# A change to a kernel

A Trainium2 kernel in raw Bass. Each change is traced through the code before it is run; then its result is given, and at the end why.

## The inputs

The reference program's inputs, by name, type and shape:

~~~text
L0_attn_x: float32 [4, 1024, 128]
L0_attn_log_A_real: float32 [128, 64]
L0_attn_A_imag: float32 [128, 64]
L0_attn_C_re: float32 [128, 64]
L0_attn_C_im: float32 [128, 64]
L0_attn_log_dt: float32 [128]
L0_attn_D: float32 [128]
L0_attn_ln_w: float32 [128]
L0_attn_ln_b: float32 [128]
L0_ffn_Wg: float32 [8, 128]
L0_ffn_W1: float32 [8, 341, 128]
L0_ffn_W2: float32 [8, 341, 128]
L0_ffn_W3: float32 [8, 128, 341]
L1_attn_W_query: float32 [128, 128]
L1_attn_W_key: float32 [128, 128]
L1_attn_W_value: float32 [128, 128]
L1_ffn_Wg: float32 [128, 8]
L1_ffn_bg: float32 [8]
L1_ffn_Wt: float32 [128, 1]
L1_ffn_bt: float32 [1]
L1_ffn_W1: float32 [8, 128, 512]
L1_ffn_b1: float32 [8, 512]
L1_ffn_W2: float32 [8, 512, 128]
L1_ffn_b2: float32 [8, 128]
~~~

## The kernel

This version passes the check below. Parts that the changes do not touch are left out, as marked.

~~~python
import math
from contextlib import ExitStack
import numpy as np
import concourse.bass as bass
from concourse import mybir
F32 = mybir.dt.float32
F32R = mybir.dt.float32r
ALU = mybir.AluOpType
ACT = mybir.ActivationFunctionType
AX = mybir.AxisListType
B, L, H = 4, 1024, 128
N = 64
P = 128
G = L // P
W = B * P
E = 8
# ... lines 17 to 22 left out
T = G * B
NC = (2 * B * L - E) // W + E
WA, WC = 2 * HID0, 2 * HID0 + J0 * P
assert NC % 2 == 1
GW = 10
# ... lines 28 to 30 left out
LO = 32
LAGS = 2 * LO
# ... lines 33 to 35 left out
C = 512
CT = C // P
M = C // P
# ... lines 39 to 48 left out
        self.sem, self.n = sem, 0
    def mark(self, instruction):
        instruction.then_inc(self.sem, 1)
        self.n += 1
        return self.n
def program(nc, x, state_params, log_dt, skip, ln_w, ln_b, wg0, w0, lag_row,
            dft_fwd, dft_inv, wqkv, wg1, gate_bias, w1_1, b1, w2_1, b2, out):
    ctx = ExitStack()
    with ctx:
        def sb(name, shape, dt=F32):
            return ctx.enter_context(nc.sbuf_tensor(name, shape, dt))
        def sem(name):
            return ctx.enter_context(nc.semaphore(name))
        kernel_dram = nc.dram_tensor("kernel_dram", (H, LO, LO), F32).ap()
        gates_dram = nc.dram_tensor("gates_dram", (T, E, P), F32).ap()
        x_slots = nc.dram_tensor("x_slots", (NC * W, H), F32).ap()
        y_slots = nc.dram_tensor("y_slots", (NC * W, H), F32).ap()
        WCOLS = 2 * E * HID1 + 3 * P + GW + 6
        w_hi = sb("w_hi", [P, WCOLS], F32R)
        w_lo = sb("w_lo", [P, WCOLS], F32R)
        xn = sb("xn", [P, G, W])
        acc = sb("acc", [P, G, W])
        gate2 = sb("gate2", [P, 2, T])
        slot = sb("slot", [P, 2, T], mybir.dt.int32)
# ... lines 73 to 88 stand in the diff
        b1_sb = sb("b1_sb", [P, E * J1])
        b2_sb = sb("b2_sb", [P, E])
        mid = sb("mid", [P, 6, 2 * B])
        mid_mv = sb("mid_mv", [P, 2, B, 2])
# ... lines 93 to 98 stand in the diff
        zeros = tmp("zeros", [P, W])
        before = tmp("before", [P, P])
# ... lines 101 to 108 left out
        kc = tmp("kc", [P, 2, 7, CH, LAGS])
# ... lines 110 to 122 left out
        hid_lo = tmp("hid_lo", [P, J0, W], F32R)
        yo = tmp("yo", [P, 2, 4, P])
        phase.close()
        phase = ExitStack()
        fwd = tmp("fwd", [P, CT, 2, C])
        prod = tmp("prod", [P, 8, W])
        inv = tmp("inv", [P, M, 2, C])
        z = tmp("z", [P, M, 2, 2, W])
# ... lines 131 to 136 stand in the diff
        phase = ExitStack()
        xt1_hi = tmp("xt1_hi", [P, G, W], F32R)
# ... lines 139 to 151 stand in the diff
        hid1 = tmp("hid1", [P, 4, W])
        hid1_hi = tmp("hid1_hi", [P, 4, W], F32R)
# ... lines 154 to 162 left out
        ps = ctx.enter_context(nc.psum_tensor("ps", [P, 8, W], F32))
# ... lines 164 to 210 left out
        second_in = [sem(f"second_in{g}") for g in range(G)]
        kernel_in = sem("kernel_in")
# ... lines 213 to 218 stand in the diff
        k_t_copied = sem("k_t_copied")
        khat_mm = sem("khat_mm")
# ... lines 221 to 229 left out
        skip_done = sem("skip_done")
# ... lines 231 to 242 left out
        xt1_hi_done = sem("xt1_hi_done")
        xt1_lo_done = sem("xt1_lo_done")
        logits1_done = sem("logits1_done")
        logits1_read = sem("logits1_read")
        gates_out = sem("gates_out")
        gate_exp_done = sem("gate_exp_done")
        gate_soft = sem("gate_soft")
        gates1_done = sem("gates1_done")
        gates1_turned = sem("gates1_turned")
        gates1_copied = sem("gates1_copied")
        qkv_mm = sem("qkv_mm")
        qkv_hi_done = sem("qkv_hi_done")
        qkv_lo_done = sem("qkv_lo_done")
        s_done = sem("s_done")
# ... lines 257 to 262 stand in the diff
        pv_done = sem("pv_done")
        pv_copied = sem("pv_copied")
# ... lines 265 to 277 left out
        row_step = sem("row_step")
# ... lines 279 to 293 left out
        pieces1 = [(wqkv, lambda a: a.rearrange("p (k e) -> p k e", k=3), QKV, 3 * P), (wg1, lambda a: a, GATE1, GW)]
        for e in range(E):
# ... lines 296 to 310 stand in the diff
                sp.dma_start(xn[:, g, :].rearrange("p (b h) -> p b h", b=B),
                             x[:, g * P:(g + 1) * P, :].rearrange("b p h -> p b h")).then_inc(x_in[g], 16)
            sp.dma_start(small[:], state_params).then_inc(small_in, 16)
            for half in range(2):
                sp.dma_start(ks[half * N:(half + 1) * N, 0, :],
                             log_dt[half * HH:(half + 1) * HH].partition_broadcast(N)).then_inc(small_in, 16)
            sp.dma_start(consts[:], lag_row.partition_broadcast(P)).then_inc(small_in, 16)
# ... lines 318 to 320 left out
                         zeros[:].unsqueeze(1).broadcast_to((P, NC, W))).then_inc(zeros_out, 16)
            for n, (src, view, col, cols) in enumerate(pieces1):
# ... lines 323 to 334 stand in the diff
                    heads = half * HH + c * CH
                    sp.dma_start(kernel_dram[heads:heads + CH].rearrange("j m n -> m j n"),
                                 k_out[:, c % 2, half]).then_inc(k_stored[c % 2], 16)
# ... lines 338 to 366 left out
            all_chunks(sp, chunk_loads)
            y_store(NC - 1, 0)
# ... lines 369 to 374 stand in the diff
                    sp.wait_ge(x1_done, g - 1)
# ... lines 376 to 385 stand in the diff
            for e in range(4):
                gate1_load(0, e)
# ... lines 388 to 407 left out
        def _(pool):
            nc.gpsimd.memset(zeros[:], 0.0).then_inc(zeros_done, 1)
            nc.gpsimd.memset(ident[:], 0.0).then_inc(pool_step, 1)
# ... lines 411 to 413 left out
            nc.gpsimd.affine_select(out=ident[:], in_=ident[:], compare_op=ALU.not_equal, fill=1.0, base=0,
                                    pattern=[[-1, P]], channel_multiplier=1).then_inc(ident_done, 1)
            nc.gpsimd.affine_select(out=before[:], in_=before[:], compare_op=ALU.is_gt, fill=0.0, base=0,
                                    pattern=[[1, P]], channel_multiplier=-1).then_inc(ident_done, 1)
            for n, (_, _, col, cols) in enumerate(pieces1):
# ... lines 419 to 426 stand in the diff
            pool.wait_ge(slots_done, 3)
            for t in range(T):
# ... lines 429 to 449 left out
            for t in range(T):
                nc.gpsimd.indirect_dma_start(rows(acc, t), None, y_slots, of_slots(0, t)).then_inc(first_in, 16)
            pool.wait_ge(z_ready, M)
            def second_outputs(g):
# ... lines 454 to 459 stand in the diff
            for_batch = lambda a: a.rearrange("p (b h) -> p b h", b=B)
            def skip_term(g):
                nc.gpsimd.tensor_tensor(for_batch(xn[:, g]), for_batch(xn[:, g]), row(0), ALU.mult).then_inc(skip_done, 1)
            skip_term(0)
            for g in range(G):
# ... lines 465 to 467 left out
                nc.gpsimd.tensor_tensor(for_batch(xs[:, g % 2]), for_batch(xs[:, g % 2]), row(2), ALU.add).then_inc(xb_done, 1)
                if g + 1 < G:
# ... lines 470 to 475 stand in the diff
            w_next = [0]
            def weights(count):
                for n in range(w_next[0], min(w_next[0] + count, len(pieces1))):
                    _, _, col, cols = pieces1[n]
                    act_e.wait_ge(wst1_in[n % 2], 16 * (n // 2 + 1))
                    copy(w_hi[:, col:col + cols], wst1[:, n % 2, 0:cols]).then_inc(w1_hi_done, 1)
                    w_next[0] = n + 1
            act_e.wait_ge(stats_done, 1)
            nc.scalar.activation(rstd[:], mv[:, :, 1], ACT.Sqrt, bias=eps[:]).then_inc(root_done, 1)
            for g in range(G):
                act_e.wait_ge(xt_done, g + 1)
                copy(xt[:, g % 2], ps[:, g % 2]).then_inc(xt_copied, 1)
                weights(1)
            act_e.wait_ge(decay_done, 1)
            nc.scalar.activation(ks[:, 5], ks[:, 4], ACT.Tanh, scale=0.5).then_inc(trig_done, 1)
            nc.scalar.activation(ks[:, 6], ks[:, 4], ACT.Exp).then_inc(trig_done, 1)
            act_e.wait_ge(top2_done, 1)
            nc.scalar.activation(p2, m2, ACT.Exp).then_inc(top2_exp_done, 1)
            act_e.wait_ge(phase_done, 1)
# ... lines 495 to 497 left out
            def k_copy(c):
                for half in range(2):
                    act_e.wait_ge(k_mm_done, 2 * c + half + 1)
                    if c >= 2 and half == 0:
                        act_e.wait_ge(k_stored[c % 2], 32 * (c // 2))
                    copy(k_out[:, c % 2, half], ps[0:LO, 4 + 2 * (c % 2) + half].rearrange("p (a b) -> p a b", a=CH)).then_inc(k_copied, 1)
            for c in range(KC):
                s = c % 2
                act_e.wait_ge(decay_done, c + 2)
                nc.scalar.activation(kc[:, s, 3], kc[:, s, 3], ACT.Exp).then_inc(exp_done, 1)
                act_e.wait_ge(phase_done, c + 2)
                nc.scalar.activation(kc[:, s, 4], kc[:, s, 0], ACT.Sin, scale=TWO_PI).then_inc(sin_done, 1)
                nc.scalar.activation(kc[:, s, 5], kc[:, s, 0], ACT.Sin, scale=TWO_PI / 2).then_inc(sin_done, 1)
                act_e.wait_ge(sin_done, 3 * c + 2)
# ... lines 512 to 515 left out
            def up_high(q, k, s):
                act_e.wait_ge(wraw_in[s], (k + 1) * 16)
                copy(wc[:, s, 0, 0:WA], wraw[:, s, 0:WA]).then_inc(up_hi_done, 1)
            def down_high(q, s):
                if not (isinstance(q, int) and q < 2):
                    act_e.wait_ge(chunk_done, q - 1)
                copy(wc[:, s, 0, WA:WC], wraw[:, s, WA:WC]).then_inc(down_hi_done, 1)
            def input_high(q, s):
                act_e.wait_ge(xct_done, q + 1)
                copy(xct_hi[:, s], ps[:, 6]).then_inc(xct_hi_done, 1)
            def output_half(q, k, s):
                act_e.wait_ge(chunk_done, q + 1)
                act_e.wait_ge(y_stored[s], (k + 1) * 16)
                copy(yo[:, s], y_parts[:, :, 1]).then_inc(y_half_copied, 1)
            def chunk_act(q, k, s):
                for j in range(J0):
                    f, r = width0(j), (s + j) % 2
                    act_e.wait_ge(up_done, q * J0 + j + 1)
# ... lines 534 to 544 left out
            act_e.wait_ge(tables_done, 2 * KC)
            act_e.wait_ge(w1_lo_done, len(pieces1))
# ... lines 547 to 549 left out
            all_chunks(act_e, chunk_act)
            output_half(NC - 1, (NC - 1) // 2, 0)
            act_e.wait_ge(k_t_done, 1)
            for a in range(2):
                copy(k_t[:, 4 * a:4 * a + 4], ps[:, a].rearrange("p (t h) -> p t h", t=4)).then_inc(k_t_copied, 1)
            for m in range(M):
                act_e.wait_ge(khat_mm, m + 1)
                copy(khat[:, m].rearrange("p (c r) h -> p r c h", c=2),
                     ps[:, 4 + m].rearrange("p (r c h) -> p r c h", r=2, c=2)).then_inc(khat_copied, 1)
            def root(i, signal, wait):
                act_e.wait_ge(*wait)
                nc.scalar.activation(mid[:, 2 * i, 0:B], mid_mv[:, i, :, 1], ACT.Sqrt, bias=eps[:]).then_inc(signal, 1)
            def high_part(g):
                act_e.wait_ge(xt1_done, g + 1)
                copy(xt1_hi[:, g], ps[:, 4 + g % 2]).then_inc(xt1_hi_done, 1)
            for g in range(G):
                root(0, root1_done, (mid_stats, g + 1))
                if g >= 1:
# ... lines 568 to 577 stand in the diff
                    copy(turned_dst(pt_hi, n, a), turned_src(a)).then_inc(pt_hi_done, 1)
            def softmax_exp(n):
# ... lines 580 to 611 stand in the diff
                    nc.scalar.activation(hid1[:, u % 4], ps[:, u % 4], ACT.Gelu_apprx_tanh, bias=b1_sb[:, u:u + 1])
                    nc.scalar.activation(hid1_hi[:, u % 4], ps[:, u % 4], ACT.Gelu_apprx_tanh,
                                         bias=b1_sb[:, u:u + 1]).then_inc(hid1_done, 1)
            with act_e.Fori(0, G) as g:
                hidden1(g)
        @block.vector
        def _(dve):
            step = Tally(dve_step)
            need = lambda v: dve.wait_ge(dve_step, v)
            tt, ts, stt = nc.vector.tensor_tensor, nc.vector.tensor_scalar, nc.vector.scalar_tensor_tensor
            mul, add, sub = ALU.mult, ALU.add, ALU.subtract
# ... lines 623 to 625 left out
            def inverse_root(r, var, t):
                v = step.mark(nc.vector.reciprocal(r, r))
# ... lines 628 to 632 left out
                v = step.mark(ts(t, t, -0.5, 1.5, mul, add))
# ... lines 634 to 636 left out
            for g in range(G):
# ... lines 638 to 642 left out
                for b in range(B):
                    last = nc.vector.bn_aggr(mv[:, g * B + b], stats[:, (g % 2) * B + b])
            last.then_inc(stats_done, 1)
            dve.wait_ge(root_done, 1)
            inverse_root(rstd[:], mv[:, :, 1], newton[:])
            for g in range(G):
                for b in range(B):
                    t = g * B + b
                    v = nc.vector.tensor_scalar(xn[:, g, b * P:(b + 1) * P], xn[:, g, b * P:(b + 1) * P],
                                                mv[:, t, 0:1], rstd[:, t:t + 1], sub, mul)
# ... lines 653 to 659 left out
            v = step.mark(ts(X, X, 88.0, -87.0, ALU.min, ALU.max))
            need(v)
            v = step.mark(ts(NN, X, 1.0 / math.log(2.0), None, mul))
            need(v)
            v = step.mark(ts(NN, NN, MAGIC, MAGIC, add, sub))
# ... lines 665 to 669 left out
            v = step.mark(ts(PP, R, 1.0 / math.factorial(7), None, mul))
# ... lines 671 to 674 left out
            v = step.mark(ts(power, NN, 127.0, 2.0 ** 23, add, mul))
# ... lines 676 to 679 left out
            step.mark(ts(K(3), K(2), -1.0, None, mul))
# ... lines 681 to 684 left out
            step.mark(tt(K(10), K(9), th_hi[:].bitcast(F32), sub))
            v = step.mark(ts(K(11), th_hi[:].bitcast(F32), INV_2PI_HI, None, mul))
            need(v)
            v = step.mark(ts(K(12), K(11), MAGIC, MAGIC, add, sub))
            need(v)
            step.mark(tt(K(11), K(11), K(12), sub))
            v = step.mark(ts(K(13), K(10), INV_2PI_HI, None, mul))
# ... lines 692 to 696 left out
            v = step.mark(ts(K(15), K(14), MAGIC_13, MAGIC_13, add, sub))
            need(v)
            v = step.mark(tt(K(11), K(11), K(15), sub))
            need(v)
            v = step.mark(tt(K(16), K(11), K(13), add))
            step.mark(ts(K(12), K(14), MAGIC, MAGIC, add, sub))
            need(step.n)
            nc.vector.tensor_tensor(K(12), K(14), K(12), sub).then_inc(phase_done, 1)
            wide = lambda a: a.unsqueeze(2).broadcast_to((P, T, E))
            revb = rev.unsqueeze(1).broadcast_to((P, T, E))
# ... lines 707 to 723 left out
            tt(m2, m2, m1, sub).then_inc(top2_done, 1)
            tt(member, oh1, oh2, add).then_inc(member_done, 1)
            dve.wait_ge(top2_exp_done, 1)
            v = step.mark(ts(p1, p2, 1.0, None, add))
            need(v)
            v = step.mark(nc.vector.reciprocal(p1, p1))
# ... lines 730 to 739 left out
            src, dst, d = count_a, count_b, 1
            while d < T:
                need(step.n)
                step.mark(nc.vector.tensor_copy(dst[:, 0:d], src[:, 0:d]))
                step.mark(tt(dst[:, d:], src[:, d:], src[:, :T - d], add))
                src, dst, d = dst, src, 2 * d
            need(step.n)
            v = step.mark(tt(dst, src, in_tile, sub))
            R_ = lambda i: route[:, i]
            step.mark(ts(R_(0), src[:, T - 1], 1.0 / W, (W - 1) / 2.0 / W, mul, add))
# ... lines 750 to 779 left out
            ts(expert_of[:], expert_f[:], float(E - 1), None, ALU.min).then_inc(slots_done, 1)
# ... lines 781 to 820 left out
            def angles(c):
# ... lines 822 to 831 left out
                v1 = step.mark(tt(k(0), k(0), k(1), sub))
# ... lines 833 to 835 left out
                v1 = step.mark(ts(k(1), k(0), MAGIC, MAGIC, add, sub))
                need(v1)
                tt(k(0), k(0), k(1), sub).then_inc(phase_done, 1)
            def powers(c):
# ... lines 840 to 843 left out
                v1 = step.mark(ts(k(1), k(5), -2.0, 1.0, mul, add))
# ... lines 845 to 854 left out
                tt(g_(0), g_(0), g_(2), sub).then_inc(tables_done, 1)
                tt(g_(1), g_(1), g_(3), sub).then_inc(tables_done, 1)
# ... lines 857 to 861 left out
            def input_low(q, s):
                dve.wait_ge(xct_hi_done, q + 1)
                tt(xct_lo[:, s], ps[:, 6], xct_hi[:, s].bitcast(F32), sub).then_inc(xct_lo_done, 1)
            def down_low(q, s):
                dve.wait_ge(down_hi_done, q + 1)
                tt(wc[:, s, 1, WA:WC], wraw[:, s, WA:WC], wc[:, s, 0, WA:WC].bitcast(F32), sub).then_inc(down_lo_done, 1)
# ... lines 868 to 890 left out
            for half, (o_re, o_im) in enumerate(((sub, add), (add, sub))):
                m = slice(2 * half, 2 * half + 2)
# ... lines 893 to 895 left out
            for m in range(M):
# ... lines 897 to 910 left out
                tt(Z(0, 0), Z(0, 0), T_(0), sub)
                tt(Z(0, 1), Z(0, 1), T_(1), add)
                step.mark(tt(Z(1, 0), Z(1, 0), T_(2), sub))
                step.mark(tt(Z(1, 1), Z(1, 1), T_(3), add))
                step.mark(tt(T_(4), T_(4), T_(5), sub))
# ... lines 916 to 919 left out
            def moments(src, i, signal):
                for b in range(B):
                    v = step.mark(nc.vector.bn_stats(stats[:, b], src[:, b * P:(b + 1) * P]))
# ... lines 923 to 926 left out
            def normalise(dst, src, i, signal):
                inverse_root(mid[:, 2 * i, 0:B], mid_mv[:, i, :, 1], mid[:, 2 * i + 1, 0:B])
                for b in range(B):
                    c = slice(b * P, (b + 1) * P)
                    last = ts(dst[:, c], src[:, c], mid_mv[:, i, b, 0:1], mid[:, 2 * i, b:b + 1], sub, mul)
# ... lines 932 to 941 left out
            def layer0_sum(g):
# ... lines 943 to 946 left out
                for k, y in enumerate((acc, prod)):
                    if k:
                        need(v)
                    for b in range(B):
                        c = slice(b * P, (b + 1) * P)
# ... lines 952 to 960 left out
            def low1(g):
                dve.wait_ge(xt1_hi_done, g + 1)
                tt(xt1_lo[:, g], ps[:, 4 + g % 2], xt1_hi[:, g].bitcast(F32), sub).then_inc(xt1_lo_done, 1)
            for g in range(G):
# ... lines 965 to 968 left out
                if g >= 1:
                    low1(g - 1)
# ... lines 971 to 992 stand in the diff
                    tt(turned_dst(pt_lo, n, a), turned_src(a), turned_dst(pt_hi, n, a).bitcast(F32), sub).then_inc(pt_lo_done, 1)
# ... lines 994 to 999 stand in the diff
                need(v)
                v = step.mark(nc.vector.reduce_max(gs[:, 0], gw, AX.X))
                need(v)
                tt(gw, gw, per_token(0), sub).then_inc(gate_soft, 1)
            def gate_weights():
                dve.wait_ge(gate_exp_done, 2)
                step.mark(nc.vector.reduce_sum(gs[:, 0], gw, AX.X))
                v = step.mark(ts(thr, thr, THRESHOLD / 2, THRESHOLD / 2, mul, add))
                need(v)
                v = step.mark(nc.vector.reciprocal(gs[:, 0], gs[:, 0]))
# ... lines 1010 to 1012 left out
                v = step.mark(tt(gw, gw, thr.broadcast_to((P, T, E)), sub))
                need(v)
                v = step.mark(ts(gw, gw, 0.0, None, ALU.max))
# ... lines 1016 to 1018 left out
                v = step.mark(ts(gs[:, 1], gs[:, 0], 0.0, None, ALU.is_equal))
# ... lines 1020 to 1022 left out
                v = step.mark(nc.vector.reciprocal(gs[:, 0], gs[:, 0]))
# ... lines 1024 to 1046 stand in the diff
                stt(part1[:, e % 2], ps[:, 4 + e % 2], b2_sb[:, e:e + 1], gate_row1[:, e % 4], add, mul).then_inc(part1_done, 1)
            def join1(g, e):
                a = acc[:, bass.ds(g, 1), :].rearrange("p a w -> p (a w)")
# ... lines 1050 to 1058 left out
            def hidden1(g, first=False, last=False):
                for u in range(UN1):
                    e, j = divmod(u, J1)
                    dve.wait_ge(hid1_done, g * UN1 + u + 1)
                    tt(hid1_lo[:, u % 4], hid1[:, u % 4], hid1_hi[:, u % 4].bitcast(F32), sub).then_inc(hid1_lo_done, 1)
                    if not (first and e == 0):
                        to, ex = (g, e - 1) if e else (g - 1, E - 1)
                        if j == 2:
                            weigh1(to, ex)
                        if j == 3:
# ... lines 1069 to 1075 stand in the diff
            hidden1(G - 1, last=True)
            weigh1(G - 1, E - 1)
# ... lines 1078 to 1080 left out
        def _(pe):
            mm = nc.tensor.matmul
            def three(dst, a_hi, a_lo, b_hi, b_lo, first=True, last=True):
                mm(dst, a_lo, b_hi, start=first, stop=False)
                mm(dst, a_hi, b_lo, start=False, stop=False)
                return mm(dst, a_hi, b_hi, start=False, stop=last)
# ... lines 1087 to 1094 left out
            for g in range(G):
                pe.wait_ge(xn_ready, g + 1)
                for b in range(B):
                    last = nc.tensor.transpose(ps[:, g % 2, b * P:(b + 1) * P], xn[:, g, b * P:(b + 1) * P], ident[:])
# ... lines 1099 to 1107 left out
            for c in range(KC):
# ... lines 1109 to 1111 left out
                for half in range(2):
                    states = slice(half * N, (half + 1) * N)
                    for h in range(CH):
                        o = ps[0:LO, 4 + 2 * (c % 2) + half, h * LO:(h + 1) * LO]
# ... lines 1116 to 1118 left out
            def turn_inputs(q, k, s):
                pe.wait_ge(xc_in[s], (k + 1) * 16)
                for t in range(4):
                    last = nc.tensor.transpose(ps[:, 6, t * P:(t + 1) * P], xc[:, s, t], ident[:])
                last.then_inc(xct_done, 1)
            def up(s, j):
                f, r = width0(j), (s + j) % 2
                for bank, col in ((r, 0), (2 + r, HID0)):
                    w = slice(col + j * P, col + j * P + f)
                    last = three(ps[0:f, bank], wc[:, s, 0, w], wc[:, s, 1, w], xct_hi[:, s], xct_lo[:, s])
# ... lines 1129 to 1165 left out
            for t in range(G):
                last = nc.tensor.transpose(ps[:, t // 4, (t % 4) * P:(t % 4 + 1) * P], k_nat[:, t * P:(t + 1) * P], ident[:])
# ... lines 1168 to 1189 left out
            def logits1(g):
                pe.wait_ge(xt1_lo_done, g + 1)
                for b in range(B):
                    c = slice(b * P, (b + 1) * P)
                    o = ps[:, 6, (g * B + b) * GW:(g * B + b + 1) * GW]
                    w = slice(GATE1, GATE1 + GW)
                    last = three(o, xt1_hi[:, g, c], xt1_lo[:, g, c], w_hi[:, w], w_lo[:, w])
                last.then_inc(logits1_done, 1)
            def turn1(g):
                pe.wait_ge(xn1_done, g + 1)
                for b in range(B):
                    last = nc.tensor.transpose(ps[:, 4 + g % 2, b * P:(b + 1) * P], xn1[:, g % 2, b * P:(b + 1) * P], ident[:])
# ... lines 1202 to 1204 left out
            for g in range(G):
                c, t = divmod(g, CT)
# ... lines 1207 to 1215 left out
                        logits1(g - 2)
                    turn1(g - 1)
# ... lines 1218 to 1263 stand in the diff
                        pe.wait_ge(pt_lo_done, 2 * n - 1 + a)
                    for t in range(4):
# ... lines 1266 to 1289 stand in the diff
                three(ps[:, u % 4], w_hi[:, w], w_lo[:, w], xh, xl).then_inc(up1_done, 1)
            def down1(g, u):
                e, j = divmod(u, J1)
                pe.wait_ge(hid1_lo_done, g * UN1 + u + 1)
                w = slice(E * HID1 + u * P, E * HID1 + (u + 1) * P)
                last = three(ps[:, 4 + e % 2], w_hi[:, w], w_lo[:, w], hid1_hi[:, u % 4], hid1_lo[:, u % 4],
                             first=(j == 0), last=(j == J1 - 1))
                if j == J1 - 1:
                    last.then_inc(expert1_done, 1)
            def turn_out(g):
                if g >= 2:
                    pe.wait_ge(added_done, g - 1)
                for b in range(B):
                    last = nc.tensor.transpose(ps[:, 6 + g % 2, b * P:(b + 1) * P], acc[:, g, b * P:(b + 1) * P], ident[:])
                last.then_inc(final_done, 1)
            def experts1(g, last):
                for u in range(UN1):
# ... lines 1307 to 1309 left out
                    if last and u % J1 == 0 and u // J1 >= 1:
                        pe.wait_ge(join1_done, (u // J1) * E)
# ... lines 1312 to 1318 stand in the diff
                experts1(g, False)
            experts1(G - 1, True)
            pe.wait_ge(join1_done, G * E)
            turn_out(G - 1)
def kernel(**inputs):
# ... lines 1324 to 1328 left out
    out = nc.dram_tensor("out", (B, L, H), F32, kind="ExternalOutput").ap()
    program(nc, out=out, **aps)
    return run_bass_kernel_spmd(nc, [arrays], core_ids=[0]).results[0]["out"]
def layout(a):
    def by_state(p):
        return p.reshape(2, HH, N).transpose(0, 2, 1).reshape(P, HH)
    freq = np.concatenate([np.arange(0, C, 2), np.arange(1, C, 2)]) + 0.5
    angle = 2 * np.pi * np.outer(np.arange(C), freq) / (2 * C)
    dft = np.stack([np.cos(angle), -np.sin(angle)]).astype(np.float32)
    fwd = dft.reshape(2, CT, P, C).transpose(2, 1, 0, 3)
    inv = dft.transpose(0, 2, 1).reshape(2, M, P, C).transpose(2, 1, 0, 3)
    d = dict(
        x=a["L0_attn_x"],
        state_params=np.stack([by_state(a["L0_attn_" + n]) for n in ("log_A_real", "A_imag", "C_re", "C_im")], 1),
        log_dt=a["L0_attn_log_dt"], skip=a["L0_attn_D"], ln_w=a["L0_attn_ln_w"], ln_b=a["L0_attn_ln_b"],
# ... lines 1344 to 1352 left out
        gate_bias=np.pad(np.concatenate([a["L1_ffn_bg"], a["L1_ffn_bt"]]), (0, GW - E - 1)),
        w1_1=a["L1_ffn_W1"],
        b1=a["L1_ffn_b1"].reshape(E * J1, P).T,
        w2_1=a["L1_ffn_W2"],
        b2=a["L1_ffn_b2"].T,
    )
    return {n: np.ascontiguousarray(v) for n, v in d.items()}
~~~

## The check

Each version is built for the chip and then run in the instruction-level simulator with its race detector on. The run must end, and the outputs must be finite and agree with the reference within bounds. A version can fail by a data race, a semaphore race, a deadlock, NaN or inf, wrong values, a read of memory that it has not written, or a refusal by the build. The simulator fills memory that was never written with NaN and refuses most reads of bytes that still belong to an earlier tile.

## Change 1, to the kernel above

~~~diff
--- before.py
+++ after.py
@@ -73,16 +73,9 @@
         expert_of = sb("expert_of", [P, NC], mybir.dt.int32)
         ident = sb("ident", [P, P])
         stats = sb("stats", [P, 2 * B, 6])
-        mv = sb("mv", [P, G * B, 2])
-        rstd = sb("rstd", [P, G * B])
-        newton = sb("newton", [P, G * B])
         eps = sb("eps", [P, 1])
-        consts = sb("consts", [P, LAGS + E])
-        lagv = consts[:, 0:LAGS]
-        rev = consts[:, LAGS:LAGS + E]
         gates = sb("gates", [P, G * B, E])
-        gates_t = sb("gates_t", [P, 2, P])
-        vec_rows = sb("vec_rows", [P, 3, P])
+        gates_t = gates[:].rearrange("p (a t) e -> p a (t e)", a=2)
         bias1 = sb("bias1", [P, GW])
         gl = sb("gl", [P, G * B, GW])
         gs = sb("gs", [P, 2, G * B])
@@ -93,6 +86,12 @@
         phase = ExitStack()
         def tmp(name, shape, dt=F32):
             return phase.enter_context(nc.sbuf_tensor(name, shape, dt))
+        mv = tmp("mv", [P, G * B, 2])
+        rstd = tmp("rstd", [P, G * B])
+        newton = tmp("newton", [P, G * B])
+        consts = tmp("consts", [P, LAGS + E])
+        lagv = consts[:, 0:LAGS]
+        rev = consts[:, LAGS:LAGS + E]
         xt = tmp("xt", [P, 2, W])
         wst1 = tmp("wst1", [P, 2, 512])
         wg0_sb = tmp("wg0_sb", [P, E])
@@ -131,6 +130,7 @@
         khat = tmp("khat", [P, M, 4, P])
         xs = tmp("xs", [P, 2, W])
         xn1 = tmp("xn1", [P, 2, W])
+        vec_rows = tmp("vec_rows", [P, 3, P])
         k_nat = z[:, 3, 0].rearrange("p a b -> p (a b)")
         k_t = z[:, 2, 0].rearrange("p a b -> p (a b)").rearrange("p (t h) -> p t h", h=P)
         phase.close()
@@ -139,13 +139,15 @@
         xt1_lo = tmp("xt1_lo", [P, G, W], F32R)
         attention = phase
         phase = ExitStack()
-        qk_hi = tmp("qk_hi", [P, 2, L], F32R)
-        qk_lo = tmp("qk_lo", [P, 2, L], F32R)
+        q_hi = tmp("q_hi", [P, 2, L], F32R)
+        q_lo = tmp("q_lo", [P, 2, L], F32R)
+        k_hi = tmp("k_hi", [P, L], F32R)
+        k_lo = tmp("k_lo", [P, L], F32R)
         v_hi = tmp("v_hi", [P, G, P], F32R)
         v_lo = tmp("v_lo", [P, G, P], F32R)
         prob = tmp("prob", [P, 2, L])
-        pt_hi = tmp("pt_hi", [P, G, C], F32R)
-        pt_lo = tmp("pt_lo", [P, G, C], F32R)
+        pt_hi = tmp("pt_hi", [P, 2, G, 2 * P], F32R)
+        pt_lo = tmp("pt_lo", [P, 2, G, 2 * P], F32R)
         sm = tmp("sm", [P, 2, 4])
         phase.close()
         phase = ExitStack()
@@ -213,6 +215,7 @@
         fwd_in = sem("fwd_in")
         inv_in = sem("inv_in")
         rows_in = sem("rows_in")
+        biases_in = sem("biases_in")
         xs_in0 = sem("xs_in0")
         xs_in1 = sem("xs_in1")
         k_t_done = sem("k_t_done")
@@ -257,6 +260,7 @@
         max_done = sem("max_done")
         exp1_done = sem("exp1_done")
         prob_done = sem("prob_done")
+        inverse_done = sem("inverse_done")
         pt_done = sem("pt_done")
         pt_hi_done = sem("pt_hi_done")
         pt_lo_done = sem("pt_lo_done")
@@ -296,15 +300,25 @@
             pieces1.append((w1_1[e], lambda a: a, e * HID1, HID1))
             pieces1.append((w2_1[e].rearrange("(j f) d -> f j d", j=J1), lambda a: a.rearrange("p (j d) -> p j d", j=J1),
                             E * HID1 + e * HID1, HID1))
-        def qkv_dst(qk, v, i):
-            return qk[:, i // 2, (i % 2) * C:(i % 2 + 1) * C] if i < 4 else v[:, 4 * (i - 4):4 * (i - 3)]
+        def qkv_piece(m):
+            if m < 4:
+                return 0, m
+            b, i = divmod(m - 4, 6)
+            return (b, 4 + i) if i < 2 else (b + 1, i - 2)
+        def qkv_after(n):
+            m = 4 + 6 * (n // G) + n % G - 1
+            return m if 1 <= n % G <= 6 and m < 6 * B else None
+        def qkv_dst(m, q, k, v):
+            b, i = qkv_piece(m)
+            half = slice((i % 2) * C, (i % 2 + 1) * C)
+            return q[:, b % 2, half] if i < 2 else k[:, half] if i < 4 else v[:, 4 * (i - 4):4 * (i - 3)]
+        def qkv_src(m):
+            bank = ps[:, (7, 4, 5, 2)[m] if m < 4 else 7]
+            return bank if qkv_piece(m)[1] < 4 else bank.rearrange("p (t e) -> p t e", t=4)
         def turned_dst(pt, n, a):
-            return pt[:, 4 * a:4 * a + 4, (n % 4) * P:(n % 4 + 1) * P]
+            return pt[:, n // 2 % 2, 4 * a:4 * a + 4, (n % 2) * P:(n % 2 + 1) * P]
         def turned_src(a):
             return ps[:, 4 + a].rearrange("p (t j) -> p t j", t=4)
-        def qkv_src(n):
-            bank = ps[:, 6 + n % 2]
-            return bank if n % 6 < 4 else bank.rearrange("p (t e) -> p t e", t=4)
         @block.sync
         def _(sp):
             for g in range(G):
@@ -323,12 +337,9 @@
                 if n >= 2:
                     sp.wait_ge(w1_lo_done, n - 1)
                 sp.dma_start(view(wst1[:, n % 2, 0:cols]), src).then_inc(wst1_in[n % 2], 16)
-            sp.dma_start(vec_rows[:, 0], skip.partition_broadcast(P)).then_inc(rows_in, 16)
-            sp.dma_start(vec_rows[:, 1], ln_w.partition_broadcast(P)).then_inc(rows_in, 16)
-            sp.dma_start(vec_rows[:, 2], ln_b.partition_broadcast(P)).then_inc(rows_in, 16)
-            sp.dma_start(bias1[:], gate_bias.partition_broadcast(P)).then_inc(rows_in, 16)
-            sp.dma_start(b1_sb[:], b1).then_inc(rows_in, 16)
-            sp.dma_start(b2_sb[:], b2).then_inc(rows_in, 16)
+            sp.dma_start(bias1[:], gate_bias.partition_broadcast(P)).then_inc(biases_in, 16)
+            sp.dma_start(b1_sb[:], b1).then_inc(biases_in, 16)
+            sp.dma_start(b2_sb[:], b2).then_inc(biases_in, 16)
             for c in range(KC):
                 sp.wait_ge(k_copied, 2 * c + 2)
                 for half in range(2):
@@ -369,6 +380,9 @@
             sp.wait_ge(chunk_done, NC)
             sp.dma_start(k_nat, kernel_dram.rearrange("h m n -> h (m n)")).then_inc(kernel_in, 16)
             sp.dma_start(fwd[:], dft_fwd).then_inc(fwd_in, 16)
+            sp.dma_start(vec_rows[:, 0], skip.partition_broadcast(P)).then_inc(rows_in, 16)
+            sp.dma_start(vec_rows[:, 1], ln_w.partition_broadcast(P)).then_inc(rows_in, 16)
+            sp.dma_start(vec_rows[:, 2], ln_b.partition_broadcast(P)).then_inc(rows_in, 16)
             sp.dma_start(inv[:], dft_inv).then_inc(inv_in, 16)
             for g in range(G):
                 if g >= 2:
@@ -376,10 +390,10 @@
                 sp.dma_start(xs[:, g % 2].rearrange("p (b h) -> p b h", b=B),
                              x[:, g * P:(g + 1) * P, :].rearrange("b p h -> p b h")).then_inc(xs_in[g % 2], 16)
             sp.wait_ge(gates1_copied, 1)
-            sp.dma_start(gates_dram.rearrange("(a t) e p -> (t e) a p", a=2), gates_t[:]).then_inc(gates_out, 16)
+            sp.dma_start(gates_dram.rearrange("(a t) e p -> (t e) a p", a=2), gates_t).then_inc(gates_out, 16)
             sp.wait_ge(gates_out, 16)
             sp.wait_ge(up1_done, 1)
-            sp.wait_ge(pv_copied, 2 * B)
+            sp.wait_ge(pv_copied, B * G // 2)
             def gate1_load(g, e):
                 src = gates_dram[bass.ds(g * B, B), e, :].partition_broadcast(P)
                 sp.dma_start(gate_row1[:, e % 4, :].rearrange("p (b t) -> p b t", b=B), src).then_inc(gate1_in[e % 4], 16)
@@ -419,8 +433,6 @@
                 pool.wait_ge(w1_hi_done, n + 1)
                 nc.gpsimd.tensor_tensor(w_lo[:, col:col + cols], wst1[:, n % 2, 0:cols],
                                         w_hi[:, col:col + cols].bitcast(F32), ALU.subtract).then_inc(w1_lo_done, 1)
-            pool.wait_ge(rows_in, 96)
-            nc.gpsimd.tensor_scalar(vec_rows[:, 0], vec_rows[:, 0], 1.0, None, ALU.add).then_inc(row_step, 1)
             of_slots = lambda k, t: bass.IndirectOffsetOnAxis(ap=slot[:, k, t:t + 1], axis=0)
             rows = lambda a, t: a[:, t // B, (t % B) * P:(t % B + 1) * P]
             pool.wait_ge(zeros_out, 16)
@@ -454,6 +466,8 @@
                 for t in range(g * B, (g + 1) * B):
                     nc.gpsimd.indirect_dma_start(rows(prod, t), None, y_slots, of_slots(1, t)).then_inc(second_in[g], 16)
             second_outputs(0)
+            pool.wait_ge(rows_in, 48)
+            nc.gpsimd.tensor_scalar(vec_rows[:, 0], vec_rows[:, 0], 1.0, None, ALU.add).then_inc(row_step, 1)
             pool.wait_ge(x_hat_done, M)
             pool.wait_ge(row_step, 1)
             row = lambda i: vec_rows[:, i].unsqueeze(1).broadcast_to((P, B, P))
@@ -470,6 +484,9 @@
                     second_outputs(g + 1)
                 pool.wait_ge(norm1_done, g + 1)
                 nc.gpsimd.tensor_tensor(for_batch(xn[:, g]), for_batch(xn[:, g]), row(1), ALU.mult).then_inc(scaled_done, 1)
+            for n in range(B * G):
+                pool.wait_ge(inverse_done, n + 1)
+                nc.gpsimd.tensor_scalar(prob[:, n % 2], prob[:, n % 2], sm[:, n % 2, 3:4], None, ALU.mult).then_inc(prob_done, 1)
         @block.scalar
         def _(act_e):
             copy = lambda dst, src: nc.scalar.activation(dst, src, ACT.Copy)
@@ -568,10 +585,9 @@
                     high_part(g - 1)
                 root(1, root2_done, (mid_stats2, g + 1))
             high_part(G - 1)
-            def qkv_high(n):
-                b, i = divmod(n, 6)
-                act_e.wait_ge(qkv_mm, n + 1)
-                copy(qkv_dst(qk_hi, v_hi, i), qkv_src(n)).then_inc(qkv_hi_done, 1)
+            def qkv_high(m):
+                act_e.wait_ge(qkv_mm, m + 1)
+                copy(qkv_dst(m, q_hi, k_hi, v_hi), qkv_src(m)).then_inc(qkv_hi_done, 1)
             def turned_high(n):
                 for a in range(2):
                     act_e.wait_ge(pt_done, 2 * n + a + 1)
@@ -580,32 +596,32 @@
                 act_e.wait_ge(max_done, n + 1)
                 nc.scalar.activation(prob[:, n % 2], ps[:, 2 * (n % 2):2 * (n % 2) + 2].rearrange("p a w -> p (a w)"), ACT.Exp,
                                      bias=sm[:, n % 2, 1:2], scale=SCALE, accum_out=sm[:, n % 2, 2:3]).then_inc(exp1_done, 1)
-            for i in range(6):
-                qkv_high(i)
+            def attended(k):
+                act_e.wait_ge(pv_done, k + 1)
+                b, t = divmod(2 * k, G)
+                copy(acc[:, t:t + 2, b * P:(b + 1) * P], ps[:, 6, 0:2 * P].rearrange("p (t j) -> p t j", t=2)).then_inc(pv_copied, 1)
+            for m in range(4):
+                qkv_high(m)
             softmax_exp(0)
+            softmax_exp(1)
             for n in range(B * G):
-                if n == 2:
+                if n == 1:
                     act_e.wait_ge(gate_soft, 1)
                     nc.scalar.activation(gl[:, :, 0:E], gl[:, :, 0:E], ACT.Exp).then_inc(gate_exp_done, 1)
                     nc.scalar.activation(gl[:, :, E:E + 1], gl[:, :, E:E + 1], ACT.Tanh, scale=0.5).then_inc(gate_exp_done, 1)
-                if n == 5:
+                turned_high(n)
+                if n == 4:
                     act_e.wait_ge(gates1_turned, 1)
-                    copy(gates_t[:], ps[:, 7, 0:2 * P].rearrange("p (a t) -> p a t", a=2)).then_inc(gates1_copied, 1)
-                b, jt = divmod(n, G)
-                turned_high(n)
-                if n + 1 < B * G:
-                    softmax_exp(n + 1)
-                if jt == G - 2 and b + 1 < B:
-                    for i in range(4):
-                        qkv_high(6 * (b + 1) + i)
-                if jt % 4 == 3:
-                    jb = jt // 4
-                    act_e.wait_ge(pv_done, 2 * b + jb + 1)
-                    copy(acc[:, 4 * jb:4 * jb + 4, b * P:(b + 1) * P],
-                         ps[:, 6].rearrange("p (t j) -> p t j", t=4)).then_inc(pv_copied, 1)
-                    if jb == 1 and b + 1 < B:
-                        for i in range(4, 6):
-                            qkv_high(6 * (b + 1) + i)
+                    copy(gates_t, ps[:, 7, 0:2 * P].rearrange("p (a t) -> p a t", a=2)).then_inc(gates1_copied, 1)
+                if n + 2 < B * G:
+                    softmax_exp(n + 2)
+                if n % G == 1 and n >= G:
+                    attended(n // 2 - 1)
+                if qkv_after(n) is not None:
+                    qkv_high(qkv_after(n))
+                if n % 2 == 1 and n >= 3 and n % G != 1:
+                    attended(n // 2 - 1)
+            attended(B * G // 2 - 1)
             def hidden1(g):
                 for u in range(UN1):
                     act_e.wait_ge(up1_done, g * UN1 + u + 1)
@@ -971,22 +987,19 @@
                 layer0_sum(g)
             second_norm(G - 1)
             low1(G - 1)
-            def qkv_low(n):
-                i = n % 6
-                dve.wait_ge(qkv_hi_done, n + 1)
-                tt(qkv_dst(qk_lo, v_lo, i), qkv_src(n), qkv_dst(qk_hi, v_hi, i).bitcast(F32), sub).then_inc(qkv_lo_done, 1)
+            def qkv_low(m):
+                dve.wait_ge(qkv_hi_done, m + 1)
+                tt(qkv_dst(m, q_lo, k_lo, v_lo), qkv_src(m), qkv_dst(m, q_hi, k_hi, v_hi).bitcast(F32), sub).then_inc(qkv_lo_done, 1)
             def row_max(n):
                 s = n % 2
                 dve.wait_ge(s_done, n + 1)
                 v = step.mark(nc.vector.reduce_max(sm[:, s, 0:1], ps[:, 2 * s:2 * s + 2].rearrange("p a w -> p (a w)"), AX.X))
                 need(v)
                 ts(sm[:, s, 1:2], sm[:, s, 0:1], -SCALE, None, mul).then_inc(max_done, 1)
-            def probabilities(n):
+            def inverse_sum(n):
                 s = n % 2
                 dve.wait_ge(exp1_done, n + 1)
-                v = step.mark(nc.vector.reciprocal(sm[:, s, 3:4], sm[:, s, 2:3]))
-                need(v)
-                ts(prob[:, s], prob[:, s], sm[:, s, 3:4], None, mul).then_inc(prob_done, 1)
+                nc.vector.reciprocal(sm[:, s, 3:4], sm[:, s, 2:3]).then_inc(inverse_done, 1)
             def turned_low(n):
                 for a in range(2):
                     dve.wait_ge(pt_hi_done, 2 * n + a + 1)
@@ -994,6 +1007,7 @@
             gw, thr = gl[:, :, 0:E], gl[:, :, E:E + 1]
             per_token = lambda i: gs[:, i].unsqueeze(2).broadcast_to((P, T, E))
             def gate_logits():
+                dve.wait_ge(biases_in, 48)
                 dve.wait_ge(logits1_done, G)
                 v = step.mark(tt(gl[:], ps[:, 6, 0:T * GW].rearrange("p (t e) -> p t e", e=GW),
                                  bias1[:].unsqueeze(1).broadcast_to((P, T, GW)), add))
@@ -1024,23 +1038,21 @@
                 need(v)
                 tt(gates[:], gw, per_token(0), mul).then_inc(gates1_done, 1)
             gate_logits()
-            for i in range(6):
-                qkv_low(i)
+            for m in range(4):
+                qkv_low(m)
             row_max(0)
+            row_max(1)
+            inverse_sum(0)
             for n in range(B * G):
                 if n == 3:
                     gate_weights()
-                b, jt = divmod(n, G)
-                probabilities(n)
                 if n + 1 < B * G:
-                    row_max(n + 1)
+                    inverse_sum(n + 1)
                 turned_low(n)
-                if jt == G - 2 and b + 1 < B:
-                    for i in range(4):
-                        qkv_low(6 * (b + 1) + i)
-                if jt == G - 1 and b + 1 < B:
-                    for i in range(4, 6):
-                        qkv_low(6 * (b + 1) + i)
+                if n + 2 < B * G:
+                    row_max(n + 2)
+                if qkv_after(n) is not None:
+                    qkv_low(qkv_after(n))
             def weigh1(g, e):
                 dve.wait_ge(gate1_in[e % 4], 16 * (2 * g + e // 4 + 1))
                 dve.wait_ge(expert1_done, g * E + e + 1)
@@ -1069,7 +1081,7 @@
                             join1(to, ex)
                     if last and j == 1 and e >= 1:
                         add_final(e - 1)
-            dve.wait_ge(pv_copied, 2 * B)
+            dve.wait_ge(pv_copied, B * G // 2)
             hidden1(0, first=True)
             with dve.Fori(1, G - 1) as g:
                 hidden1(g)
@@ -1218,46 +1230,34 @@
             logits1(G - 2)
             turn1(G - 1)
             logits1(G - 1)
-            def qkv(n):
-                b, i = divmod(n, 6)
-                if n >= 2:
-                    pe.wait_ge(qkv_lo_done, n - 1)
-                bank = ps[:, 6 + n % 2]
+            def qkv(m):
+                b, i = qkv_piece(m)
+                if m >= 4:
+                    pe.wait_ge(qkv_lo_done, m)
+                src = qkv_src(m)
                 cols = slice(b * P, (b + 1) * P)
                 if i < 4:
                     w = slice(QKV + (i // 2) * P, QKV + (i // 2 + 1) * P)
                     gr = slice(4 * (i % 2), 4 * (i % 2) + 4)
-                    last = three(bank.rearrange("p (t j) -> p t j", t=4), w_hi[:, w], w_lo[:, w],
+                    last = three(src.rearrange("p (t j) -> p t j", t=4), w_hi[:, w], w_lo[:, w],
                                  xt1_hi[:, gr, cols], xt1_lo[:, gr, cols])
                 else:
                     w = slice(QKV + 2 * P, QKV + 3 * P)
                     for t in range(4):
                         gr = 4 * (i - 4) + t
-                        last = three(bank[:, t * P:(t + 1) * P], xt1_hi[:, gr, cols], xt1_lo[:, gr, cols], w_hi[:, w], w_lo[:, w])
+                        last = three(src[:, t], xt1_hi[:, gr, cols], xt1_lo[:, gr, cols], w_hi[:, w], w_lo[:, w])
                 last.then_inc(qkv_mm, 1)
             def scores(n):
-                jt = n % G
-                pe.wait_ge(qkv_lo_done, 6 * (n // G) + 4)
+                b, jt = divmod(n, G)
+                pe.wait_ge(qkv_lo_done, 4 + 6 * b if jt >= 4 or b == 0 else 3 + 6 * b)
                 if n >= 2:
                     pe.wait_ge(exp1_done, n - 1)
                 j = slice(jt * P, (jt + 1) * P)
                 for a in range(2):
                     i = slice(a * C, (a + 1) * C)
-                    last = three(ps[:, 2 * (n % 2) + a], qk_hi[:, 1, j], qk_lo[:, 1, j], qk_hi[:, 0, i], qk_lo[:, 0, i])
+                    last = three(ps[:, 2 * (n % 2) + a], k_hi[:, j], k_lo[:, j], q_hi[:, b % 2, i], q_lo[:, b % 2, i])
                 last.then_inc(s_done, 1)
-            pe.wait_ge(gate_soft, 1)
-            for i in range(6):
-                qkv(i)
-            scores(0)
-            scores(1)
-            for n in range(B * G):
-                if n == 4:
-                    pe.wait_ge(gates1_done, 1)
-                    flat = gates[:].rearrange("p t e -> p (t e)")
-                    for a in range(2):
-                        last = nc.tensor.transpose(ps[:, 7, a * P:(a + 1) * P], flat[:, a * P:(a + 1) * P], ident[:])
-                    last.then_inc(gates1_turned, 1)
-                b, jt = divmod(n, G)
+            def turn_probabilities(n):
                 pe.wait_ge(prob_done, n + 1)
                 for a in range(2):
                     if n >= 1:
@@ -1266,24 +1266,41 @@
                         last = nc.tensor.transpose(ps[:, 4 + a, t * P:(t + 1) * P],
                                                    prob[:, n % 2, (4 * a + t) * P:(4 * a + t + 1) * P], ident[:])
                     last.then_inc(pt_done, 1)
-                if jt == G - 2 and b + 1 < B:
-                    pe.wait_ge(pv_copied, 2 * b + 1)
-                    pe.wait_ge(gates1_copied, 1)
-                    for i in range(4):
-                        qkv(6 * (b + 1) + i)
+            def attend(k, half):
+                pe.wait_ge(pt_lo_done, 4 * k + 4)
+                pe.wait_ge(qkv_lo_done, 4 + 6 * (2 * k // G) + 1 + half)
+                if k and half == 0:
+                    pe.wait_ge(pv_copied, k)
+                for t in range(4 * half, 4 * half + 4):
+                    last = three(ps[:, 6, 0:2 * P], v_hi[:, t], v_lo[:, t], pt_hi[:, k % 2, t], pt_lo[:, k % 2, t],
+                                 first=(t == 0), last=(t == G - 1))
+                if half:
+                    last.then_inc(pv_done, 1)
+            pe.wait_ge(gate_soft, 1)
+            for m in range(4):
+                qkv(m)
+            scores(0)
+            scores(1)
+            for n in range(B * G):
+                turn_probabilities(n)
                 if n + 2 < B * G:
                     scores(n + 2)
-                if jt % 4 == 3:
-                    pe.wait_ge(pt_lo_done, 2 * n + 2)
-                    pe.wait_ge(qkv_lo_done, 6 * (b + 1) + (4 if jt == G - 1 and b + 1 < B else 0))
-                    for t in range(G):
-                        last = three(ps[:, 6], v_hi[:, t], v_lo[:, t], pt_hi[:, t], pt_lo[:, t],
-                                     first=(t == 0), last=(t == G - 1))
-                    last.then_inc(pv_done, 1)
-                    if jt == G - 1 and b + 1 < B:
-                        pe.wait_ge(pv_copied, 2 * b + 2)
-                        for i in range(4, 6):
-                            qkv(6 * (b + 1) + i)
+                if n == 4:
+                    pe.wait_ge(gates1_done, 1)
+                    pe.wait_ge(qkv_lo_done, 7)
+                    flat = gates[:].rearrange("p t e -> p (t e)")
+                    for a in range(2):
+                        last = nc.tensor.transpose(ps[:, 7, a * P:(a + 1) * P], flat[:, a * P:(a + 1) * P], ident[:])
+                    last.then_inc(gates1_turned, 1)
+                    pe.wait_ge(gates1_copied, 1)
+                if n % G == 1 and n >= G:
+                    attend(n // 2 - 1, n % 2)
+                if qkv_after(n) is not None:
+                    qkv(qkv_after(n))
+                if n >= 2 and n % G != 1:
+                    attend(n // 2 - 1, n % 2)
+            attend(B * G // 2 - 1, 0)
+            attend(B * G // 2 - 1, 1)
             def up1(g, u):
                 xh, xl = (t[:, bass.ds(g, 1), :].rearrange("p a w -> p (a w)") for t in (xt1_hi, xt1_lo))
                 w = slice(u * P, (u + 1) * P)
@@ -1312,7 +1329,7 @@
                         turn_out(u // J1 - 1)
             pe.wait_ge(w1_lo_done, len(pieces1))
             pe.wait_ge(exp1_done, B * G)
-            pe.wait_ge(pv_copied, 2 * B)
+            pe.wait_ge(pv_copied, B * G // 2)
             for u in range(3):
                 up1(0, u)
             with pe.Fori(0, G - 1) as g:
~~~

### Trace

1. Hunks in order.
- Allocation: `mv`, `rstd`, `newton`, `consts` move to the first `tmp` phase. `gates_t` becomes a view of `gates`. `vec_rows` moves after `xn1`. `qk_*` splits into double `q_*` and single `k_*`, and `pt_*` becomes two buffers of [G, 256].
- Semaphores: `biases_in`, `inverse_done`.
- Helpers: `qkv_piece`, `qkv_after`, `qkv_dst`, `qkv_src` (banks 7, 4, 5, 2, then 7), `turned_dst`.
- sync: three bias DMAs on `biases_in`, row DMAs after `chunk_done`, `pv_copied` target 16.
- pool: later `rows_in` wait, new loop scaling `prob`.
- scalar, vector: new order, `attended`, `inverse_sum`.
- tensor: `attend` in halves on bank 6, gate transposes on bank 7.

2. Space, in bytes. HID1 = 512, so WCOLS = 8192+384+10+6 = 8592, and both weight tensors take 68736. `xn` and `acc` add 32768. Small ones: `gate2` 256, `slot` 256, `expert_of` 92, `ident` 512, `stats` 192, `eps` 4, `gates` 1024, `bias1` 40, `gl` 1280, `gs` 256, `b1_sb` 128, `b2_sb` 32, `mid` 192, `mid_mv` 64. The permanent sum is 105832. Attention: xt1 32768, q 16384, k 8192, v 8192, `prob` 8192, pt 32768, `sm` 32, together 106528. The total is 212360. The Trainium skill's SBUF page leaves about 208 KiB = 212992 per partition. It fits with a few hundred bytes over; rounding three small tensors up to 32 bytes costs 56. Tight, but inside.

3. Are the moved early buffers overwritten while live? `consts` is read by the routing (`rev`) and the angle tables (`lagv`). On sync the loop `sp.wait_ge(k_copied, 2 * c + 2)` runs over every c before `all_chunks(sp, chunk_loads)`, and copied kernels need finished tables. So chunk loads come after the last `lagv` read. `mv` dies before that. The exact phase boundaries are left out.

4. `vec_rows` sits at offset 96 KiB of its phase (fwd 16, prod 16, inv 16, z 32, khat 8, xs 4, xn1 4). Its DMAs follow `chunk_done, NC`. What the chunk phase had at that offset is left out. The pool wait is 48 = three DMAs of 16, the full count, ahead of the add; `row_step` 1 precedes the first `row(0)`. No printed line waits for 96 any more.

5. The removed 96 wait also covered the biases. `bias1` is first read in `gate_logits`, after `biases_in, 48`. `b1_sb` is read by scalar in `hidden1`, after its `gate_soft` wait, which vector raises after 48. `b2_sb` is read by vector itself. All three have an order.

6. `gates_t` over `gates`: view 32x8 to 2x128, matching the two transposes. Scalar writes it after `gates1_turned`, so tensor has read both halves. The DMA waits `gates1_copied`.

7. Piece numbering. m=0..3 are q,q,k,k of b0; 4,5 are v0; 6..9 q,k of b1; 10,11 v1; the last are 22,23 = v3. `qkv_after`: n=1..6 gives 4..9, n=9 gives 10, n=25 gives 22, n=26 gives 23, n=27 gives 24, refused by `m < 6 * B`. All 24 are made once, in the same order on three engines.

8. First banks. `gate_soft` means vector has passed `low1(7)` and the bank 6 logits, so banks 4, 5 and 2 are read out. `scores(0)` waits `qkv_lo_done` 4, covering all four pieces, before banks 0..5 are reused. For m>=4, `pe.wait_ge(qkv_lo_done, m)` frees bank 7, and vector's read follows scalar's via `qkv_hi_done`, so neither pair collides.

9. Single `k`: does m=8 overwrite a k still needed? At n=5 tensor issues `scores(7)`, the last of b0, then `qkv(8)`. The TensorE page has matmuls complete in program order, so `qkv_mm` 9 follows those reads. At n=6 `scores(8)` waits 9: pieces 6, 7, 8 are present, and jt=0 needs only the first k half. `scores(12)` waits 10. Piece 9 writes the other half meanwhile. For b2, q buffer 0 is rewritten at n=11, after `scores(7)`.

10. Single `v`: n=8 issues `attend(3, 0)`, n=9 issues `attend(3, 1)` before `qkv(10)`. At n=10 `qkv(11)` precedes `attend(4, 0)`, which waits 11 (piece 10 landed); n=11 waits 12. For k=0, n=2 waits 5 and n=3 waits 6. The old v survives until read.

11. Two pt buffers. Rows 2k and 2k+1 fill columns 0:128 and 128:256 of buffer k%2; `attend(k)` waits 4k+4. Row 2k+4 reuses it, yet its `pt_done` comes from transposes after `attend(k, 1)` at n=2k+3. In bank 6 the group opens with start at t=0 and closes at t=7. Between halves tensor writes only other banks, so the written bits of bank 6 stay.

12. `attended`: n=3 takes 0, n=5 takes 1, n=7 takes 2, n=9 takes 3 before `qkv_high(10)`, n=31 takes 14, and the tail takes 15. Sixteen increments equal `B * G // 2`. `attend(k, 0)` waits `pv_copied` k: at n=4 it needs 1, delivered at scalar's n=3. The destination `acc[:, t:t+2, ...]` has shape [P,2,128] like its source.

13. Softmax ring. `inverse_sum(0)` raises 1, pool scales slot 0, `turn_probabilities(0)` goes. Row n needs `inverse_sum(n)` at vector's n-1, needing `softmax_exp(n)` at scalar's n-2, needing `row_max(n)` at vector's n-2, needing `scores(n)` at tensor's n-2. No cycle. `prob` slot n%2 is rewritten by `softmax_exp(n + 2)` after `turned_high(n)` saw both `pt_done` marks. `sm[..., 3:4]` is rewritten only after that exponential, so after pool's read. Pool touches SBUF only, and its [P,1] scalar is ordered by `inverse_done`; each Q7 core uses its own partitions.

14. Gates at n=4: tensor waits `gates1_done` (vector n=3, fed by scalar's n=1) and `qkv_lo_done` 7 (piece 6, vector n=3). Scalar's n=4 copies after `turned_high(4)`, whose transposes are issued earlier; tensor waits `gates1_copied` before `qkv(7)`. Bank 7 is handed over cleanly and nothing waits backwards.

15. Overlay by the attention phase: `pt_lo` at 88..104 KiB covers `xs`, `xn1`, `vec_rows`. `turned_low(0)` follows pool's first `prob_done`, behind pool's row work consumed through `xb_done` and `scaled_done`, and tensor's reads of `xn1`. Later `gate_row1` and `part1` start after `pv_copied` 16, so v and prob are dead. Expert banks 0..3 wait `exp1_done` 32; `attend(15, 1)` waited `pt_lo_done` 64 and `qkv_lo_done` 24, freeing 4, 5 and 7.

16. Weighing: no printed line gives a fault. The remaining doubts are the margin of a few hundred bytes and what the left-out lines place under `vec_rows`. The riskiest new access is the overwrite of single-buffered `k` by piece 8, closed by `scores(n + 2)` standing before `qkv(qkv_after(n))`. The forecast is that the version passes.

Verdict before the run: it passes the check (chance of passing: 83 in 100).

### Result

The version passed the check.

## Why change 1 passed

A near version failed with a data race:

~~~text
RaceCondition: Single-core race (core 0)
WRITE(xt1_lo) without proper synchronization with prior op READ(vec_rows) which is Pool instruction #231, but this WRITE is only synchronized with Pool instructions through #230.
Prior Instruction I-855 :  PL TensorTensor out=[dt.float32@xn_set+1024:[[4096, 128], [1, 512]]] in=[dt.float32@xn_set+1024:[[4096, 128], [1, 512]], dt.float32@vec_rows_set:[[384, 128], [0, 4], [1, 128]]] op=AluOpType.mult  update:S[skip_done]++1
[cut]
~~~

From that version to this one:

~~~diff
--- before.py
+++ after.py
@@ -125,5 +125,4 @@
         phase = ExitStack()
         fwd = tmp("fwd", [P, CT, 2, C])
-        vec_rows = tmp("vec_rows", [P, 3, P])
         prod = tmp("prod", [P, 8, W])
         inv = tmp("inv", [P, M, 2, C])
@@ -132,4 +131,5 @@
         xs = tmp("xs", [P, 2, W])
         xn1 = tmp("xn1", [P, 2, W])
+        vec_rows = tmp("vec_rows", [P, 3, P])
         k_nat = z[:, 3, 0].rearrange("p a b -> p (a b)")
         k_t = z[:, 2, 0].rearrange("p a b -> p (a b)").rearrange("p (t h) -> p t h", h=P)
~~~

The easiest thing to break was the address of `vec_rows`. Pool reads `row(0)`, `row(1)` and `row(2)` throughout the layer-0 loop, while vector's `low1(g - 1)` already writes `xt1_lo` in that loop.

In the near version `vec_rows` followed `fwd`, at 16 KiB of its phase. `xt1_hi` also takes 16 KiB, so `xt1_lo[:, 0]` (16 to 18 KiB) covers all 1.5 KiB of `vec_rows`. The message names Pool #231, the `skip_done` multiply. Its offset 1024 over W = 512 is `skip_term(2)`. The write was ordered only through #230. Only `xt1_lo[:, 0]` overlaps `vec_rows`, so it was `low1(0)`.

Here `vec_rows` follows `xn1`, at 16+16+16+32+8+4+4 = 96 KiB. Both xt1 tensors end at 32 KiB; `pt_lo` (88 to 104 KiB) is what covers it. `vec_rows` lies in its second buffer (96 to 104 KiB), first written by `turned_low(2)`. That follows `turned_low(0)`, the first write of `pt_lo`, which goes back through `pt_hi_done` and `pt_done` to `pe.wait_ge(prob_done, n + 1)`. Pool raises that only in the loop after its last row read. The waits on `scaled_done`, which may add to this order, are not printed.

The deciding rule, from message and code: a tensor laid over bytes that another engine reads needs its writes to those bytes ordered after that engine's last read, here by waits.

On a chip. No chip run of this version is shown, and a pass in the simulator leaves that open.

The trace in hindsight. The forecast was right. Step 15 decided it: it placed `vec_rows` under `pt_lo` and followed `prob_done`. It did not contrast this with `xt1_lo`, the overlay that fails in the near version, and step 16 ranked the `k` overwrite as riskiest instead. Recounted: 105832 + 106528 = 212360, leaving a few hundred bytes; 24 pieces; 16 `pv_copied` increments. Steps 3 and 4 rested on left-out phase boundaries and chunk buffers, step 15 on left-out waits for `xb_done` and `scaled_done`. The pass settles, for the check, the space margin and the placement of `vec_rows`.

To carry over. When a tensor moves from permanent storage into a reused phase, compute its byte offset and each later tensor that covers it, then check that the first such write waits for the last reader of the old bytes, here a Pool loop still running while vector fills the next phase's buffers.
